# A change to a kernel

A Trainium2 kernel in raw Bass. Each change is traced through the code before it is run; then its result is given, and at the end why.

## The inputs

The reference program's inputs, by name, type and shape:

~~~text
x: float32 [100000, 128]
src: int32 [50000]
dst: int32 [50000]
edge_attr_16: float32 [50000, 16]
edge_weight: float32 [50000]
L0_gnn_lin_w: float32 [3, 128, 128]
L0_gnn_edge_w1: float32 [3, 16, 128]
L0_gnn_edge_b1: float32 [3, 128]
L0_gnn_edge_w2: float32 [3, 128, 128]
L0_gnn_edge_b2: float32 [3, 128]
L0_gnn_bias: float32 [3, 128]
L0_gnn_ln_w: float32 [3, 128]
L0_gnn_ln_b: float32 [3, 128]
L1_gnn_W: float32 [128, 128]
~~~

## The kernel

This version passes the check below. Parts that the changes do not touch are left out, as marked.

~~~python
import concourse.bass as bass
from concourse import mybir
from contextlib import ExitStack
N = 100000
E = 50000
D = 128
DE = 16
LAYERS = 3
P = 128
GT = 4
GROUPS = -(-E // (P * GT))
ITERS = GROUPS // 2
TILES = GROUPS * GT
EP = TILES * P
GE = GT * P
# ... lines 16 to 25 left out
class Count:
    def __init__(self, sem, per=1, credit=None):
        self.sem, self.per = sem, per
        self.credit = 2 * per if credit is None else credit
    def done(self, n, k=None):
        return n * self.per + (self.credit + (self.per if k is None else k))
    def free(self, n):
        return n * self.per + (self.credit - self.per)
def gnn(nc, t):
# ... lines 35 to 37 left out
    with ctx:
        def sb(name, shape, dt=f32):
            return ctx.enter_context(nc.sbuf_tensor(name, shape, dt))
        def ps(name):
            return ctx.enter_context(nc.psum_tensor(name, [P, GE], f32))
        def sem(name):
            return ctx.enter_context(nc.semaphore(name))
        ident = sb("ident", [P, P])
        lin_w = sb("lin_w", [P, LAYERS * D])
        edge_w2 = sb("edge_w2", [P, LAYERS * D])
        edge_w1 = sb("edge_w1", [DE + 1, LAYERS * D])
        out_w = sb("out_w", [P, D])
        ln_w = sb("ln_w", [P, LAYERS * D])
        ln_b = sb("ln_b", [P, LAYERS * D])
        last_bias = sb("last_bias", [P, D])
        carry = sb("carry", [3, LAYERS * D])
# ... lines 54 to 59 left out
        is_tail_b = sb("is_tail_b", [P, TILES])
# ... lines 61 to 68 left out
        tmp_b = sb("tmp_b", [P, TILES])
# ... lines 70 to 73 left out
        src_a = sb("src_a", [P, TILES], i32)
        dst_a = sb("dst_a", [P, TILES], i32)
# ... lines 76 to 83 stand in the diff
        own = sb("own", [P, 2 * TILES])
        src_row_idx = sb("src_row_idx", [P, TILES], i32)
# ... lines 86 to 88 left out
        before = sb("before", [P, GT * GE])
        dis_t = sb("dis_t", [TQ, GT * P])
        first_head = sb("first_head", [TQ, GT])
        first_idx = sb("first_idx", [TQ, GT], i32)
        first_v = sb("first_v", [TQ, GT * D])
# ... lines 94 to 99 stand in the diff
        stage_idx = sb("stage_idx", [P, 2 * GT], i32)
        stage_idx2 = sb("stage_idx2", [P, 2 * GT], i32)
        stage_idx3 = sb("stage_idx3", [P, 2 * GT], i32)
        stage_row = sb("stage_row", [P, 2 * 2 * GT])
        stage_cols = sb("stage_cols", [P, 2 * 4 * GT])
        gat = sb("gat", [P, 2 * GE])
        rows = sb("rows", [P, 2 * GE], i32)
        rows_src = sb("rows_src", [P, 2 * GE], i32)
        attr = sb("attr", [DE + 1, 2 * GE])
        rank3 = sb("rank3", [3, 2 * GE])
        eq = sb("eq", [P, 2 * GE])
        same_src = attr_s
        rT = sb("rT", [P, GE])
# ... lines 113 to 124 stand in the diff
            return psU[q][b % 2][0:rows, (b // 2) * P:(b // 2 + 1) * P]
        def dram(name, shape, dt=f32):
            return nc.dram_tensor(name, shape, dt, kind="Internal").ap()
        node_tab = dram("node_tab", (N, 2))
        attr_d = dram("attr_d", (DE + 1, EP))
# ... lines 130 to 135 left out
        credits_ = sem("credits_")
        loaded = sem("loaded")
        zeroed = sem("zeroed")
        v_zeroed = sem("v_zeroed")
        dve_step = sem("dve_step")
# ... lines 141 to 154 left out
        own_kept = Count(sem("own_kept"))
        x_in = [sem("x_in0"), sem("x_in1")]
        x_based = Count(sem("x_based"))
        base_out = [sem("base_out0"), sem("base_out1")]
        dup_rows = [sem("dup_rows0"), sem("dup_rows1")]
        dup_done = Count(sem("dup_done"))
        idx_ready = sem("idx_ready")
        staged = sem("staged")
        gathered = [sem("gathered0"), sem("gathered1")]
        xd_in = [sem("xd_in0"), sem("xd_in1")]
        x1_out = [sem("x1_out0"), sem("x1_out1")]
        rows_in = [sem("rows_in0"), sem("rows_in1")]
        stored = [sem("stored0"), sem("stored1")]
        var_ready = sem("var_ready")
        root_ready = sem("root_ready")
        sum_var = Count(sem("sum_var"))
        sum_root = Count(sem("sum_root"))
        row_var = Count(sem("row_var"))
        row_root = Count(sem("row_root"))
        normed = Count(sem("normed"))
        g_ready = Count(sem("g_ready"))
        T_done = Count(sem("T_done"))
        hT_ready = Count(sem("hT_ready"))
# ... lines 178 to 183 stand in the diff
        carried = Count(sem("carried"), GT)
        stat_done = Count(sem("stat_done"), GT)
        U_free = Count(sem("U_free"))
        y_ready = Count(sem("y_ready"))
        act_done = Count(sem("act_done"))
        h_ready = Count(sem("h_ready"))
        x1_ready = Count(sem("x1_ready"))
        zz_ready = Count(sem("zz_ready"))
        T2_done = Count(sem("T2_done"))
        zT_ready = Count(sem("zT_ready"))
        V_done = Count(sem("V_done"))
# ... lines 195 to 198 left out
        eqs_ready = Count(sem("eqs_ready"))
        M_done = Count(sem("M_done"))
        m_ready = Count(sem("m_ready"))
        C_done = Count(sem("C_done"))
        c_ready = Count(sem("c_ready"))
        def G(l, i, q):
            return i * 2 + (GROUPS * l + q)
        def cut(buf, q, b, w=P):
            return buf[:, (q * GT + b) * w:(q * GT + b + 1) * w]
        def part(buf, q, w=GE):
            return buf[:, q * w:(q + 1) * w]
        block = ctx.enter_context(nc.Block())
        @block.sync
        def _(sp):
            def load(dst, src):
                sp.dma_start(dst, src).then_inc(loaded, 16)
# ... lines 215 to 224 left out
            load(ew_a[:, :], t["ew_a"])
            load(before[:, :], t["before"])
            load(lin_w[:, :].rearrange("p (l d) -> p l d", l=LAYERS), t["lin_w"].rearrange("l p d -> p l d"))
            load(edge_w2[:, :].rearrange("p (l d) -> p l d", l=LAYERS), t["edge_w2"].rearrange("l p d -> p l d"))
            load(edge_w1[:, :].rearrange("p (l d) -> p l d", l=LAYERS), t["edge_w1"].rearrange("l p d -> p l d"))
# ... lines 230 to 235 stand in the diff
            sp.dma_start(attr_s[:, :], t["attr_t"].rearrange("j (c r) -> (j c) r", c=8)).then_inc(attr_loaded, 16)
            sp.wait_ge(zeroed, 1)
# ... lines 238 to 241 left out
            for l in range(2):
                sp.dma_start(h_tab[l][0:1, :], zeros[0:1, 0:D]).then_inc(stored[l], 16)
# ... lines 244 to 314 left out
        def _(pool):
            steps = [0]
            def hold(s, value):
                if isinstance(value, int):
                    pool.wait_ge(s, value)
                    return
                r = pool.to_reg(value)
                pool.wait_ge(credits_, 1)
                pool.wait_ge(s, r)
# ... lines 324 to 370 left out
            for l in range(LAYERS):
                last = l == LAYERS - 1
                if l:
                    for q in range(2):
                        pool.wait_ge(stored[q], 16 + 16 * ITERS * l)
# ... lines 376 to 381 left out
                def layer(i, first):
                    for q in range(2):
                        n = G(l, i, q)
                        at = i * (-2 * GT) + (GROUPS - 1 - q) * GT
                        hold(T_done.sem, T_done.free(n))
# ... lines 387 to 391 left out
                        pool.tensor_copy(part(stage_idx, q, GT), idx[:, bass.ds(at, GT)]).then_inc(staged, 1)
                        hold(staged, i * 2 + (steps[0] + q + 1))
                        for b in reversed(range(GT)):
                            pool.indirect_dma_start(
                                cut(gat, q, b), None, table[:, :],
                                bass.IndirectOffsetOnAxis(ap=cut(stage_idx, q, b, 1), axis=0),
                                bounds_check=bound, oob_is_err=False).then_inc(gathered[q], 16)
                        if last:
                            for b in range(GT):
                                pool.indirect_dma_start(
# ... lines 402 to 416 stand in the diff
                pool.wait_ge(x1_out[q], 16 * GT * ITERS)
            pool.wait_ge(v_zeroed, 16)
            for j in range(GT):
                pool.indirect_dma_start(
                    first_v[:, j * D:(j + 1) * D], None, v_tab[:, :],
                    bass.IndirectOffsetOnAxis(ap=first_idx[:, j:j + 1], axis=0),
                    bounds_check=tab_bound, oob_is_err=False).then_inc(firsts_in, 16)
            def add_messages(i, first):
                for q in range(2):
                    n = i * 2 + q
                    hold(c_ready.sem, c_ready.done(n))
                    if q or not first:
                        hold(added, n * (16 * GT))
                    pool.tensor_copy(part(stage_idx, 0, GT), add_idx[:, bass.ds(n * GT, GT)]).then_inc(staged, 1)
                    hold(staged, n + (steps[0] + 1))
                    for b in range(GT):
                        pool.indirect_dma_start(
                            out[:, :], bass.IndirectOffsetOnAxis(ap=cut(stage_idx, 0, b, 1), axis=0),
                            cut(ho, q, b), None, bounds_check=out_bound,
                            oob_is_err=True, compute_op=ALU.add).then_inc(added, 16)
            peeled(add_messages)
            pool.wait_ge(added, 16 * GT * GROUPS)
        @block.vector
        def _(dve):
            v = nc.vector
            chain = [0]
            def link(ins):
                chain[0] += 1
# ... lines 445 to 457 stand in the diff
            v.tensor_tensor(tmp_b[:, :], is_head_b[:, :], pos1, ALU.mult)
            link(v.scalar_tensor_tensor(tail_b[:, :], pos1, -FAR, is_tail_b[:, :], ALU.add, ALU.mult))
            link(v.tensor_scalar(tail_b[:, :], tail_b[:, :], FAR, None, ALU.add))
            v.tensor_tensor_scan(head_b[:, :], tmp_b[:, :], tmp_b[:, :], 0.0, ALU.max, ALU.max)
# ... lines 462 to 548 left out
            dve.wait_ge(dup_done.sem, dup_done.done(GROUPS - 1))
# ... lines 550 to 553 left out
            dve.wait_ge(own_kept.sem, own_kept.done(GROUPS - 1))
# ... lines 555 to 557 left out
            v.tensor_scalar(tmp_a[:, :], ow[:, :, 1], 1e-30, None, ALU.max).then_inc(var_ready, 1)
            dve.wait_ge(root_ready, 3)
            link(v.reciprocal(tmp_a[:, :], tmp_a[:, :]))
            link(v.tensor_tensor(cc[:, :, 3], tmp_a[:, :], earlier[:, :], ALU.mult))
            v.engine_nop().then_inc(idx_ready, 1)
# ... lines 563 to 653 stand in the diff
                    n = i * 2 + q
                    dve.wait_ge(m_ready.sem, m_ready.free(n))
                    v.tensor_copy(part(stage_cols, q, 4 * GT),
                                  cols_out[:, bass.ds(n * (4 * GT), 4 * GT)]).then_inc(dve_step, 1)
                    dve.wait_ge(dve_step, n + (start + 1))
                    dve.wait_ge(v_loaded[q], i * 48 + 48)
                    dve.wait_ge(C_done.sem, C_done.free(n))
# ... lines 661 to 668 left out
        def _(act):
            a = nc.scalar
            act.wait_ge(credits_, 1)
# ... lines 672 to 675 left out
            a.activation(sc[:, 2:3], mv[:, 1:2], ACT.Sqrt, bias=eps[:, :]).then_inc(root_ready, 1)
            with act.Fori(0, ITERS) as i:
                for q in range(2):
                    act.wait_ge(own_in[q], i * (16 * GT) + 16 * GT)
                    a.copy(own[:, bass.ds((i * 2 + q) * (2 * GT), 2 * GT)],
# ... lines 681 to 741 stand in the diff
                for q in range(2):
                    n = i * 2 + q
                    act.wait_ge(M_done.sem, M_done.done(n))
                    for b in range(GT):
                        c = (q * GT + b) * 4 + 3
                        ins = a.activation(z[:, b * P:(b + 1) * P], psZ[:, b * P:(b + 1) * P], ACT.Copy,
                                           scale=stage_cols[:, c:c + 1])
                    ins.then_inc(m_ready.sem, 1)
                    act.wait_ge(C_done.sem, C_done.done(n))
                    act.wait_ge(staged, n + 2 * ITERS * (2 + LAYERS))
                    a.copy(part(ho, q), psT[:, :]).then_inc(c_ready.sem, 1)
        @block.tensor
# ... lines 754 to 760 stand in the diff
            pe.wait_ge(seam_up, 2)
            T.matmul(psS[:, 2 * P:2 * P + 1], seam_row[0:1, 2 * P:3 * P], ident[0:1, 0:1], start=True, stop=True)
            T.matmul(psS[:, 2 * P + 1:2 * P + 2], seam_row[0:1, 3 * P:4 * P], ident[0:1, 0:1],
                     start=True, stop=True).then_inc(seam_down, 1)
            pe.wait_ge(turned_loaded, 16 * (GT + 1))
# ... lines 766 to 826 stand in the diff
                    pe.wait_ge(v_loaded[q], i * 48 + 48)
# ... lines 828 to 855 left out
    prev, after = np.concatenate([none, dst_p[:-1]]), np.concatenate([dst_p[1:], none])
# ... lines 857 to 859 left out
    before = (c[None, None, :] < (c.reshape(GT, P).T)[:, :, None]).astype(np.float32).reshape(P, GT * GE)
# ... lines 861 to 883 left out
~~~

## The check

Each version is built for the chip and then run in the instruction-level simulator with its race detector on. The run must end, and the outputs must be finite and agree with the reference within bounds. A version can fail by a data race, a semaphore race, a deadlock, NaN or inf, wrong values, a read of memory that it has not written, or a refusal by the build. The simulator fills memory that was never written with NaN and refuses most reads of bytes that still belong to an earlier tile.

## Change 1, to the kernel above

~~~diff
--- before.py
+++ after.py
@@ -76,8 +76,8 @@
         dst_a_prev = sb("dst_a_prev", [P, TILES], i32)
         dump_a = sb("dump_a", [P, TILES])
         ew_a = sb("ew_a", [P, TILES])
-        is_head_a = sb("is_head_a", [P, TILES])
-        tmp_a = sb("tmp_a", [P, TILES])
+        is_head_a = is_tail_b
+        tmp_a = tmp_b
         src_f = sb("src_f", [P, TILES])
         cols = sb("cols", [P, TILES * 4])
         cols_out = sb("cols_out", [P, TILES * 4])
@@ -94,6 +94,7 @@
         attr_s = sb("attr_s", [P, EP // 8])
         root_s = sb("root_s", [P, EP // 8])
         y, ho, x1, v_in, zz = (root_s[:, k * 2 * GE:(k + 1) * 2 * GE] for k in range(5))
+        zT = root_s[:, 10 * GE:11 * GE]
         xin = sb("xin", [P, 2 * CW])
         xout = sb("xout", [P, 2 * CW])
         base = sb("base", [P, D])
@@ -113,12 +114,18 @@
         hT = sb("hT", [P, GE])
         z = sb("z", [P, GE])
         xd = sb("xd", [P, 2 * GE])
+        z2 = sb("z2", [P, GE])
+        ln_cols = sb("ln_cols", [P, 2 * LAYERS])
         stats = sb("stats", [P, GT * 6])
+        rstats = sb("rstats", [P, GT * 6])
+        rmv = sb("rmv", [P, 2 * GT * 2])
+        rsc = sb("rsc", [P, 2 * GT * 2])
         mv = sb("mv", [P, 2 * GT * 2])
         sc = sb("sc", [P, 2 * GT * 2])
         eps = sb("eps", [P, 1])
         junk = root_s[:, 0:GT * GE]
         psT, psR, psZ = (ps(n) for n in ("psT", "psR", "psZ"))
+        psH = ps("psH")
         psS = psZ
         psU = [[ps("psU00"), ps("psU01")], [ps("psU10"), ps("psU11")]]
         def sums(q, b, rows=P):
@@ -178,6 +185,7 @@
         R_done = Count(sem("R_done"))
         rT_ready = Count(sem("rT_ready"))
         Z_done = Count(sem("Z_done"))
+        zr_ready = Count(sem("zr_ready"))
         z_ready = Count(sem("z_ready"))
         eq_ready = Count(sem("eq_ready"))
         U_done = Count(sem("U_done"), GT)
@@ -230,6 +238,9 @@
             load(out_w[:, :], t["out_w"])
             load(ln_w[:, :], t["ln_w"].rearrange("(o l) d -> o (l d)", o=1).broadcast_to([P, LAYERS * D]))
             load(ln_b[:, :], t["ln_b"].rearrange("(o l) d -> o (l d)", o=1).broadcast_to([P, LAYERS * D]))
+            with nc.allow_non_contiguous_dma(reason="six columns"):
+                load(ln_cols[:, 0:LAYERS], t["ln_w"].rearrange("l d -> d l"))
+                load(ln_cols[:, LAYERS:2 * LAYERS], t["ln_b"].rearrange("l d -> d l"))
             load(last_bias[:, :], t["bias"][LAYERS - 1:LAYERS, :].broadcast_to([P, D]))
             load(carry[1:2, :], t["bias"].rearrange("(o l) d -> o (l d)", o=1))
             load(carry[2:3, :], t["edge_b2"].rearrange("(o l) d -> o (l d)", o=1))
@@ -402,15 +413,18 @@
                                     cut(xd, q, b), None, t["x"][:, :],
                                     bass.IndirectOffsetOnAxis(ap=cut(stage_idx2, q, b, 1), axis=0),
                                     bounds_check=node_bound, oob_is_err=False).then_inc(xd_in[q], 16)
-                    if last:
-                        for q in range(2):
-                            hold(x1_ready.sem, x1_ready.done(i * 2 + q))
-                            for b in range(GT):
-                                pool.indirect_dma_start(
-                                    out[:, :], bass.IndirectOffsetOnAxis(ap=cut(stage_idx3, q, b, 1), axis=0),
-                                    cut(x1, q, b), None, bounds_check=node_bound,
-                                    oob_is_err=False).then_inc(x1_out[q], 16)
+                        if last and (q or not first):
+                            send_x1(*((i, 0) if q else (i - 1, 1)))
+                def send_x1(i, q):
+                    hold(x1_ready.sem, x1_ready.done(i * 2 + q))
+                    for b in range(GT):
+                        pool.indirect_dma_start(
+                            out[:, :], bass.IndirectOffsetOnAxis(ap=cut(stage_idx3, q, b, 1), axis=0),
+                            cut(x1, q, b), None, bounds_check=node_bound,
+                            oob_is_err=False).then_inc(x1_out[q], 16)
                 peeled(layer)
+                if last:
+                    send_x1(ITERS - 1, 1)
                 steps[0] += 2 * ITERS
             for q in range(2):
                 pool.wait_ge(stored[q], 16 + 16 * ITERS * LAYERS)
@@ -445,13 +459,13 @@
                 ins.then_inc(dve_step, 1)
                 dve.wait_ge(dve_step, chain[0])
             for c in (sum_var, sum_root, row_var, row_root, own_kept, x_based, dup_done, normed, g_ready, T_done, hT_ready, R_done, rT_ready,
-                      Z_done, z_ready, eq_ready, U_done, carried, stat_done, U_free, y_ready, act_done, h_ready,
+                      Z_done, zr_ready, z_ready, eq_ready, U_done, carried, stat_done, U_free, y_ready, act_done, h_ready,
                       x1_ready, zz_ready, T2_done, zT_ready, V_done, eqs_ready, M_done, m_ready, C_done,
                       c_ready):
                 dve.sem_inc(c.sem, c.credit)
             dve.sem_inc(credits_, 1)
             v.memset(eps[:, :], LN_EPS)
-            dve.wait_ge(loaded, 16 * 22)
+            dve.wait_ge(loaded, 16 * 24)
             pos1, tile0, tile1 = (pos_b[:, k * TILES:(k + 1) * TILES] for k in range(3))
             v.tensor_tensor(is_head_b[:, :], dst_b[:, :], dst_b_prev[:, :], ALU.not_equal)
             link(v.tensor_tensor(is_tail_b[:, :], dst_b[:, :], dst_b_next[:, :], ALU.not_equal))
@@ -563,91 +577,144 @@
             for l in range(LAYERS):
                 first, last = l == 0, l == LAYERS - 1
                 LW = slice(l * D, (l + 1) * D)
-                K = 6 if first or last else 3
-                start = chain[0]
-                with dve.Fori(0, ITERS) as i:
-                    for q in range(2):
-                        n = G(l, i, q)
-                        k = [0]
-                        def step(ins, alone=False):
-                            k[0] += 1
-                            ins.then_inc(dve_step, 1)
-                            value = i * (2 * K) + (start + q * K + k[0])
-                            if alone:
-                                value = dve.to_reg(value)
-                                dve.wait_ge(credits_, 1)
-                            dve.wait_ge(dve_step, value)
-                        def stc(c):
-                            return part(stage_cols, q, 4 * GT).rearrange("p (b k) -> p b k", k=4)[:, :, c]
-                        def col(buf, b, c, w):
-                            return buf[:, q * w * GT + b * w + c:q * w * GT + b * w + c + 1]
-                        m2 = part(mv, q, 2 * GT).rearrange("p (b k) -> p b k", k=2)
-                        s2 = part(sc, q, 2 * GT).rearrange("p (b k) -> p b k", k=2)
-                        dve.wait_ge(act_done.sem, act_done.free(n))
-                        step(v.tensor_copy(part(stage_cols, q, 4 * GT),
-                                           cols[:, bass.ds(i * (-8 * GT) + (GROUPS - 1 - q) * (4 * GT), 4 * GT)]))
-                        if first:
-                            dve.wait_ge(gathered[q], i * (16 * GT) + 16 * GT)
-                            for b in range(GT):
-                                ins = v.bn_stats(stats[:, 6 * b:6 * b + 6], cut(gat, q, b))
-                            step(ins, alone=True)
-                            for b in range(GT):
-                                ins = v.bn_aggr(m2[:, b, :], stats[:, 6 * b:6 * b + 6])
-                            ins.then_inc(row_var.sem, 1)
-                            dve.wait_ge(row_root.sem, row_root.done(n))
-                            step(v.reciprocal(s2[:, :, 0], s2[:, :, 0]))
-                            step(v.tensor_tensor(s2[:, :, 0], s2[:, :, 0], stc(3), ALU.mult))
-                            v.scalar_tensor_tensor(s2[:, :, 1], m2[:, :, 0], -1.0, s2[:, :, 0],
-                                                   ALU.mult, ALU.mult).then_inc(normed.sem, 1)
+                start, k = [chain[0]], [0]
+                K = (14, 8, 16)[l]
+                def step(ins, i, alone=False):
+                    k[0] += 1
+                    ins.then_inc(dve_step, 1)
+                    settle(dve_step, i * K + (start[0] + k[0]), alone)
+                def settle(s, value, alone=True):
+                    if alone and not isinstance(value, int):
+                        value = dve.to_reg(value)
+                        dve.wait_ge(credits_, 1)
+                    dve.wait_ge(s, value)
+                def mvs(q):
+                    return part(mv, q, 2 * GT).rearrange("p (b k) -> p b k", k=2)
+                def scs(q):
+                    return part(sc, q, 2 * GT).rearrange("p (b k) -> p b k", k=2)
+                def stc(q, c):
+                    return part(stage_cols, q, 4 * GT).rearrange("p (b k) -> p b k", k=4)[:, :, c]
+                def col(buf, q, b, c, w):
+                    at = (q * GT + b) * w + c
+                    return buf[:, at:at + 1]
+                def row_stats(buf, q, at, i):
+                    r = part(rmv, q, 2 * GT).rearrange("p (b k) -> p b k", k=2)
+                    for b in range(GT):
+                        ins = v.bn_stats(rstats[:, 6 * b:6 * b + 6], cut(buf, q, b))
+                    step(ins, i, alone=True)
+                    for b in range(GT):
+                        ins = v.bn_aggr(r[:, b, :], rstats[:, 6 * b:6 * b + 6])
+                    ins.then_inc(row_var.sem, 1)
+                def row_scales(q, at, done, extra, i):
+                    r = part(rmv, q, 2 * GT).rearrange("p (b k) -> p b k", k=2)
+                    s2 = part(rsc, q, 2 * GT).rearrange("p (b k) -> p b k", k=2)
+                    dve.wait_ge(row_root.sem, row_root.done(at))
+                    step(v.reciprocal(s2[:, :, 0], s2[:, :, 0]), i)
+                    if extra is not None:
+                        step(v.tensor_tensor(s2[:, :, 0], s2[:, :, 0], extra, ALU.mult), i)
+                    v.scalar_tensor_tensor(s2[:, :, 1], r[:, :, 0], -1.0, s2[:, :, 0],
+                                           ALU.mult, ALU.mult).then_inc(done.sem, 1)
+                def norm_stats(i, q, i0):
+                    dve.wait_ge(g_ready.sem, g_ready.free(G(l, i, q)))
+                    dve.wait_ge(gathered[q], i * (16 * GT) + 16 * GT)
+                    row_stats(gat, q, None, i0)
+                def norm_scales(i, q, i0):
+                    at = i * (-4 * 2 * GT) + (GROUPS - 1 - q) * (4 * GT)
+                    dis_src = cols[:, bass.ds(at, 4 * GT)].rearrange("p (b k) -> p b k", k=4)[:, :, 3]
+                    row_scales(q, G(l, i, q), normed, dis_src, i0)
+                def columns(i, q, i0):
+                    dve.wait_ge(act_done.sem, act_done.free(G(l, i, q)))
+                    step(v.tensor_copy(part(stage_cols, q, 4 * GT),
+                                       cols[:, bass.ds(i * (-8 * GT) + (GROUPS - 1 - q) * (4 * GT), 4 * GT)]), i0)
+                def equal(i, q, bs):
+                    n = G(l, i, q)
+                    if bs[0] == GT - 1:
                         dve.wait_ge(rows_in[q], i * 48 + (48 * (ITERS * l + 1)))
                         dve.wait_ge(U_done.sem, U_done.free(n))
-                        for b in range(GT):
-                            ins = v.tensor_scalar(cut(eq, q, b), cut(rows, q, b), col(stage_cols, b, 0, 4),
-                                                  None, ALU.is_equal)
+                    for b in bs:
+                        ins = v.tensor_scalar(cut(eq, q, b), cut(rows, q, b), col(stage_cols, q, b, 0, 4),
+                                              None, ALU.is_equal)
+                    if bs[-1] == 0:
                         ins.then_inc(eq_ready.sem, 1)
-                        if first:
-                            dve.wait_ge(g_ready.sem, g_ready.done(n))
-                        for s, b in enumerate(reversed(range(GT))):
-                            dve.wait_ge(U_done.sem, U_done.done(n, s + 1))
-                            v.tensor_copy(carry[0:1, LW], sums(q, b, 1)).then_inc(carried.sem, 1)
-                            ins = v.bn_stats(stats[:, 6 * b:6 * b + 6], sums(q, b))
-                            ins.then_inc(stat_done.sem, 1)
-                        all_stats = dve.to_reg(stat_done.done(n))
-                        dve.wait_ge(credits_, 1)
-                        dve.wait_ge(stat_done.sem, all_stats)
-                        for b in range(GT):
-                            ins = v.bn_aggr(m2[:, b, :], stats[:, 6 * b:6 * b + 6])
-                        step(ins)
-                        v.tensor_tensor(s2[:, :, 0], m2[:, :, 1], stc(2), ALU.mult).then_inc(sum_var.sem, 1)
-                        dve.wait_ge(sum_root.sem, sum_root.done(n))
-                        step(v.reciprocal(s2[:, :, 0], s2[:, :, 0]))
-                        v.tensor_tensor(s2[:, :, 0], s2[:, :, 0], stc(1), ALU.mult)
-                        for b in range(GT):
-                            ins = v.scalar_tensor_tensor(cut(y, q, b), sums(q, b),
-                                                         col(mv, b, 0, 2), ln_w[:, LW], ALU.subtract, ALU.mult)
-                        ins.then_inc(U_free.sem, 1)
-                        dve.wait_ge(U_free.sem, U_free.done(n))
-                        for b in range(GT):
-                            ins = v.scalar_tensor_tensor(cut(y, q, b), cut(y, q, b), col(sc, b, 0, 2),
-                                                         ln_b[:, LW], ALU.mult, ALU.add)
-                        ins.then_inc(y_ready.sem, 1)
-                        if last:
-                            m = i * 2 + q
-                            dve.wait_ge(h_ready.sem, h_ready.done(m))
-                            dve.wait_ge(xd_in[q], i * (16 * GT) + 16 * GT)
-                            step(v.tensor_tensor(part(x1, q), part(xd, q), part(y, q), ALU.add))
-                            for b in range(GT):
-                                ins = v.bn_stats(stats[:, 6 * b:6 * b + 6], cut(x1, q, b))
-                            step(ins, alone=True)
-                            for b in range(GT):
-                                ins = v.bn_aggr(m2[:, b, :], stats[:, 6 * b:6 * b + 6])
-                            ins.then_inc(row_var.sem, 1)
-                            dve.wait_ge(row_root.sem, row_root.done(m + GROUPS))
-                            step(v.reciprocal(s2[:, :, 0], s2[:, :, 0]))
-                            v.scalar_tensor_tensor(s2[:, :, 1], m2[:, :, 0], -1.0, s2[:, :, 0],
-                                                   ALU.mult, ALU.mult).then_inc(x1_ready.sem, 1)
-                        assert k[0] == K, (l, k[0])
-                chain[0] += K * 2 * ITERS
+                def join(i, q):
+                    n = G(l, i, q)
+                    dve.wait_ge(zr_ready.sem, zr_ready.done(n))
+                    for b in reversed(range(GT)):
+                        zb = z[:, b * P:(b + 1) * P]
+                        ins = v.scalar_tensor_tensor(z2[:, b * P:(b + 1) * P], psH[:, b * P:(b + 1) * P],
+                                                     col(stage_cols, q, b, 3, 4), zb, ALU.mult, ALU.add)
+                    ins.then_inc(z_ready.sem, 1)
+                def take(i, q, s):
+                    b = GT - 1 - s
+                    dve.wait_ge(U_done.sem, U_done.done(G(l, i, q), s + 1))
+                    v.tensor_copy(carry[0:1, LW], sums(q, b, 1)).then_inc(carried.sem, 1)
+                    v.bn_stats(stats[:, 6 * b:6 * b + 6], sums(q, b)).then_inc(stat_done.sem, 1)
+                def finish(i, q, i0):
+                    n = G(l, i, q)
+                    m2, s2 = mvs(q), scs(q)
+                    settle(stat_done.sem, stat_done.done(n))
+                    for b in range(GT):
+                        ins = v.bn_aggr(m2[:, b, :], stats[:, 6 * b:6 * b + 6])
+                    step(ins, i0)
+                    v.tensor_tensor(s2[:, :, 0], m2[:, :, 1], stc(q, 2), ALU.mult).then_inc(sum_var.sem, 1)
+                    dve.wait_ge(sum_root.sem, sum_root.done(n))
+                    step(v.reciprocal(s2[:, :, 0], s2[:, :, 0]), i0)
+                    step(v.tensor_tensor(s2[:, :, 0], s2[:, :, 0], stc(q, 1), ALU.mult), i0)
+                    if not last:
+                        v.scalar_tensor_tensor(s2[:, :, 1], m2[:, :, 0], -1.0, s2[:, :, 0],
+                                               ALU.mult, ALU.mult).then_inc(y_ready.sem, 1)
+                        return
+                    for b in range(GT):
+                        ins = v.scalar_tensor_tensor(cut(y, q, b), sums(q, b), col(mv, q, b, 0, 2),
+                                                     ln_w[:, LW], ALU.subtract, ALU.mult)
+                    ins.then_inc(U_free.sem, 1)
+                    dve.wait_ge(U_free.sem, U_free.done(n))
+                    for b in range(GT):
+                        ins = v.scalar_tensor_tensor(cut(y, q, b), cut(y, q, b), col(sc, q, b, 0, 2),
+                                                     ln_b[:, LW], ALU.mult, ALU.add)
+                    step(ins, i0)
+                    dve.wait_ge(xd_in[q], i * (16 * GT) + 16 * GT)
+                    dve.wait_ge(zz_ready.sem, zz_ready.free(i * 2 + q))
+                    step(v.scalar_tensor_tensor(part(x1, q), part(y, q), 0.0, part(xd, q), ALU.max, ALU.add), i0)
+                    row_stats(x1, q, None, i0)
+                    row_scales(q, i * 2 + (GROUPS + q), x1_ready, None, i0)
+                def one(i, q, more, more2):
+                    nx = (i, 1) if q == 0 else (i + 1, 0)
+                    if more:
+                        columns(*nx, i)
+                    take(i, q, 0)
+                    if more:
+                        equal(*nx, (3, 2))
+                    take(i, q, 1)
+                    if more:
+                        equal(*nx, (1, 0))
+                    if first and more2:
+                        norm_stats(i + 1, q, i)
+                    take(i, q, 2)
+                    if more and not first:
+                        join(*nx)
+                    take(i, q, 3)
+                    if first and more2:
+                        norm_scales(i + 1, q, i)
+                    finish(i, q, i)
+                if first:
+                    for q in range(2):
+                        norm_stats(0, q, 0)
+                        norm_scales(0, q, 0)
+                columns(0, 0, 0)
+                equal(0, 0, (3, 2, 1, 0))
+                if not first:
+                    join(0, 0)
+                start[0] += k[0]
+                k[0] = 0
+                with dve.Fori(0, ITERS - 1) as i:
+                    for q in range(2):
+                        one(i, q, True, True)
+                assert k[0] == K, (l, k[0])
+                k[0] = 0
+                one(ITERS - 1, 0, True, False)
+                one(ITERS - 1, 1, False, False)
+                chain[0] = start[0] + K * (ITERS - 1) + k[0]
             start = chain[0]
             with dve.Fori(0, ITERS) as i:
                 for q in range(2):
@@ -681,61 +748,115 @@
                            part(stage_row, q, 2 * GT)).then_inc(own_kept.sem, 1)
             act.wait_ge(var_ready, 3)
             a.activation(tmp_a[:, :], tmp_a[:, :], ACT.Sqrt).then_inc(root_ready, 1)
-            def roots(done, var, q):
-                s = part(sc, q, 2 * GT).rearrange("p (b k) -> p b k", k=2)[:, :, 0]
+            def roots(done, to, var, q):
+                s = part(to, q, 2 * GT).rearrange("p (b k) -> p b k", k=2)[:, :, 0]
                 a.activation(s, var, ACT.Sqrt, bias=eps[:, :]).then_inc(done.sem, 1)
+            def second(buf, q, c):
+                return part(buf, q, 2 * GT).rearrange("p (b k) -> p b k", k=2)[:, :, c]
             for l in range(LAYERS):
                 first, last = l == 0, l == LAYERS - 1
                 table = v_tab if last else h_tab[l]
-                with act.Fori(0, ITERS) as i:
+                def norm_root(i, q):
+                    act.wait_ge(row_var.sem, row_var.done(G(l, i, q)))
+                    roots(row_root, rsc, second(rmv, q, 1), q)
+                def norm(i, q):
+                    act.wait_ge(normed.sem, normed.done(G(l, i, q)))
+                    for b in range(GT):
+                        c = (q * GT + b) * 2
+                        ins = a.activation(cut(gat, q, b), cut(gat, q, b), ACT.Relu,
+                                           bias=rsc[:, c + 1:c + 2], scale=rsc[:, c:c + 1])
+                    ins.then_inc(g_ready.sem, 1)
+                def turned(i, q):
+                    act.wait_ge(T_done.sem, T_done.done(G(l, i, q)))
+                    if first:
+                        a.copy(hT[:, :], psT[:, :]).then_inc(hT_ready.sem, 1)
+                    else:
+                        a.activation(hT[:, :], psT[:, :], ACT.Relu, bias=ln_cols[:, LAYERS + l - 1:LAYERS + l],
+                                     scale=ln_cols[:, l - 1:l]).then_inc(hT_ready.sem, 1)
+                def mlp(i, q):
+                    act.wait_ge(R_done.sem, R_done.done(G(l, i, q)))
+                    a.activation(rT[:, :], psR[:, :], ACT.Relu).then_inc(rT_ready.sem, 1)
+                def keep_z(i, q):
+                    n = G(l, i, q)
+                    act.wait_ge(Z_done.sem, Z_done.done(n))
+                    if first:
+                        a.copy(z2[:, :], psZ[:, :]).then_inc(z_ready.sem, 1)
+                    else:
+                        act.wait_ge(z_ready.sem, z_ready.done(n) - 1)
+                        a.copy(z[:, :], psZ[:, :]).then_inc(zr_ready.sem, 1)
+                def store(i, q):
+                    act.wait_ge(act_done.sem, act_done.done(G(l, i, q)))
+                    act.dma_start(
+                        table[1:EP + 1, :].rearrange("(c p) d -> p c d", p=P)[
+                            :, bass.ds(i * (-2 * GT) + (GROUPS - 1 - q) * GT, GT), :],
+                        part(ho, q).rearrange("p (b d) -> p b d", b=GT)).then_inc(stored[q], 16)
+                def sum_roots(i, q):
+                    act.wait_ge(sum_var.sem, sum_var.done(G(l, i, q)))
+                    roots(sum_root, sc, second(sc, q, 0), q)
+                def keep_normed(i, q):
+                    act.wait_ge(y_ready.sem, y_ready.done(G(l, i, q)))
+                    act.wait_ge(stored[q], i * 16 + (16 + 16 * ITERS * l))
+                    for b in range(GT):
+                        c = (q * GT + b) * 2
+                        ins = a.activation(cut(ho, q, b), sums(q, b), ACT.Identity,
+                                           bias=sc[:, c + 1:c + 2], scale=sc[:, c:c + 1])
+                    ins.then_inc(act_done.sem, 1)
+                    store(i, q)
+                def x1_root(i, q):
+                    act.wait_ge(row_var.sem, row_var.done(i * 2 + (GROUPS + q)))
+                    roots(row_root, rsc, second(rmv, q, 1), q)
+                def x1_norm(i, q):
+                    act.wait_ge(x1_ready.sem, x1_ready.done(i * 2 + q))
+                    act.wait_ge(T2_done.sem, T2_done.done(i * 2 + q) - 1)
+                    for b in range(GT):
+                        c = (q * GT + b) * 2
+                        ins = a.activation(zz[:, b * P:(b + 1) * P], cut(x1, q, b), ACT.Relu,
+                                           bias=rsc[:, c + 1:c + 2], scale=rsc[:, c:c + 1])
+                    ins.then_inc(zz_ready.sem, 1)
+                def keep_v(i, q):
+                    m = i * 2 + q
+                    act.wait_ge(T2_done.sem, T2_done.done(m))
+                    a.copy(zT[:, :], psT[:, :]).then_inc(zT_ready.sem, 1)
+                    act.wait_ge(V_done.sem, V_done.done(m))
+                    act.wait_ge(stored[q], i * 16 + (16 + 16 * ITERS * l))
+                    a.copy(part(ho, q), psR[:, :]).then_inc(act_done.sem, 1)
+                    store(i, q)
+                def one(i, q, more, more2, back=True):
+                    nx = (i, 1) if q == 0 else (i + 1, 0)
+                    before = (i, 0) if q == 1 else (i - 1, 1)
+                    if last and back:
+                        keep_v(*before)
+                    if more:
+                        turned(*nx)
+                        mlp(*nx)
+                        if first and more2:
+                            norm_root(i + 1, q)
+                        keep_z(*nx)
+                    sum_roots(i, q)
+                    if not last:
+                        keep_normed(i, q)
+                    if first and more2:
+                        norm(i + 1, q)
+                    if last:
+                        x1_root(i, q)
+                        x1_norm(i, q)
+                if first:
                     for q in range(2):
-                        n = G(l, i, q)
-                        m = i * 2 + q
-                        if first:
-                            act.wait_ge(row_var.sem, row_var.done(n))
-                            roots(row_root, part(mv, q, 2 * GT).rearrange("p (b k) -> p b k", k=2)[:, :, 1], q)
-                            act.wait_ge(normed.sem, normed.done(n))
-                            for b in range(GT):
-                                c = (q * GT + b) * 2
-                                ins = a.activation(cut(gat, q, b), cut(gat, q, b), ACT.Relu,
-                                                   bias=sc[:, c + 1:c + 2], scale=sc[:, c:c + 1])
-                            ins.then_inc(g_ready.sem, 1)
-                        act.wait_ge(T_done.sem, T_done.done(n))
-                        a.copy(hT[:, :], psT[:, :]).then_inc(hT_ready.sem, 1)
-                        act.wait_ge(R_done.sem, R_done.done(n))
-                        a.activation(rT[:, :], psR[:, :], ACT.Relu).then_inc(rT_ready.sem, 1)
-                        act.wait_ge(Z_done.sem, Z_done.done(n))
-                        a.copy(z[:, :], psZ[:, :]).then_inc(z_ready.sem, 1)
-                        act.wait_ge(sum_var.sem, sum_var.done(n))
-                        roots(sum_root, part(sc, q, 2 * GT).rearrange("p (b k) -> p b k", k=2)[:, :, 0], q)
-                        act.wait_ge(y_ready.sem, y_ready.done(n))
-                        act.wait_ge(stored[q], i * 16 + (16 + 16 * ITERS * l))
-                        if not last:
-                            for b in range(GT):
-                                c = (q * GT + b) * 4
-                                ins = a.activation(cut(ho, q, b), cut(y, q, b), ACT.Relu,
-                                                   scale=stage_cols[:, c + 1:c + 2])
-                            ins.then_inc(act_done.sem, 1)
-                            act.wait_ge(act_done.sem, act_done.done(n))
-                        else:
-                            a.activation(part(y, q), part(y, q), ACT.Relu).then_inc(h_ready.sem, 1)
-                            act.wait_ge(row_var.sem, row_var.done(m + GROUPS))
-                            roots(row_root, part(mv, q, 2 * GT).rearrange("p (b k) -> p b k", k=2)[:, :, 1], q)
-                            act.wait_ge(x1_ready.sem, x1_ready.done(m))
-                            for b in range(GT):
-                                c = (q * GT + b) * 2
-                                ins = a.activation(zz[:, b * P:(b + 1) * P], cut(x1, q, b), ACT.Relu,
-                                                   bias=sc[:, c + 1:c + 2], scale=sc[:, c:c + 1])
-                            ins.then_inc(zz_ready.sem, 1)
-                            act.wait_ge(T2_done.sem, T2_done.done(m))
-                            a.copy(hT[:, :], psT[:, :]).then_inc(zT_ready.sem, 1)
-                            act.wait_ge(V_done.sem, V_done.done(m))
-                            a.copy(part(ho, q), psR[:, :]).then_inc(act_done.sem, 1)
-                            act.wait_ge(act_done.sem, act_done.done(n))
-                        act.dma_start(
-                            table[1:EP + 1, :].rearrange("(c p) d -> p c d", p=P)[
-                                :, bass.ds(i * (-2 * GT) + (GROUPS - 1 - q) * GT, GT), :],
-                            part(ho, q).rearrange("p (b d) -> p b d", b=GT)).then_inc(stored[q], 16)
+                        norm_root(0, q)
+                        norm(0, q)
+                turned(0, 0)
+                mlp(0, 0)
+                keep_z(0, 0)
+                if last:
+                    one(0, 0, True, True, back=False)
+                    one(0, 1, True, True)
+                with act.Fori(1 if last else 0, ITERS - 1) as i:
+                    for q in range(2):
+                        one(i, q, True, True)
+                one(ITERS - 1, 0, True, False)
+                one(ITERS - 1, 1, False, False)
+                if last:
+                    keep_v(ITERS - 1, 1)
             for q in range(2):
                 act.wait_ge(stored[q], 16 + 16 * ITERS * LAYERS)
             with act.Fori(0, ITERS) as i:
@@ -754,7 +875,7 @@
         def _(pe):
             T = nc.tensor
             pe.wait_ge(credits_, 1)
-            pe.wait_ge(loaded, 16 * 22)
+            pe.wait_ge(loaded, 16 * 24)
             pe.wait_ge(seam_up, 1)
             T.transpose(psS[0:1, 0:P], seam[:, 0:1], ident[:, :])
             T.transpose(psS[0:1, P:2 * P], seam[:, 1:2], ident[:, :]).then_inc(seam_flat, 1)
@@ -766,61 +887,111 @@
             for j in range(GT):
                 ins = T.transpose(psR[:, j * TQ:(j + 1) * TQ], dis_t[:, j * P:(j + 1) * P], ident[0:TQ, 0:TQ])
             ins.then_inc(dis_turned, 1)
+            pe.wait_ge(idx_ready, 1)
             for l in range(LAYERS):
                 first, last = l == 0, l == LAYERS - 1
                 LW = slice(l * D, (l + 1) * D)
-                if first:
-                    pe.wait_ge(idx_ready, 1)
-                with pe.Fori(0, ITERS) as i:
-                    for q in range(2):
-                        n = G(l, i, q)
-                        m = i * 2 + q
-                        if first:
-                            pe.wait_ge(g_ready.sem, g_ready.done(n))
-                        else:
-                            pe.wait_ge(gathered[q], i * (16 * GT) + (16 * GT * (ITERS * l + 1)))
-                        pe.wait_ge(hT_ready.sem, hT_ready.done(n) - 1)
-                        if last:
-                            pe.wait_ge(zT_ready.sem, zT_ready.done(m) - 1)
-                        for b in range(GT):
-                            ins = T.transpose(psT[:, b * P:(b + 1) * P], cut(gat, q, b), ident[:, :])
-                        ins.then_inc(T_done.sem, 1)
-                        pe.wait_ge(rows_in[q], i * 48 + (48 * (ITERS * l + 1)))
-                        pe.wait_ge(rT_ready.sem, rT_ready.done(n) - 1)
-                        if last:
-                            pe.wait_ge(act_done.sem, act_done.done(n) - 1)
-                        pe.wait_ge(credits_, 1)
-                        T.matmul(psR[:, :], edge_w1[:, LW], part(attr, q), start=True, stop=True).then_inc(R_done.sem, 1)
+                def turn(i, q):
+                    n = G(l, i, q)
+                    if first:
+                        pe.wait_ge(g_ready.sem, g_ready.done(n))
+                    else:
+                        pe.wait_ge(gathered[q], i * (16 * GT) + (16 * GT * (ITERS * l + 1)))
+                    pe.wait_ge(hT_ready.sem, hT_ready.done(n) - 1)
+                    for b in range(GT):
+                        ins = T.transpose(psT[:, b * P:(b + 1) * P], cut(gat, q, b), ident[:, :])
+                    ins.then_inc(T_done.sem, 1)
+                def mlp(i, q):
+                    n = G(l, i, q)
+                    pe.wait_ge(rT_ready.sem, rT_ready.done(n) - 1)
+                    rows = i * 48 + (48 * (ITERS * l + 1))
+                    rows = rows if isinstance(rows, int) else pe.to_reg(rows)
+                    pe.wait_ge(credits_, 1)
+                    pe.wait_ge(rows_in[q], rows)
+                    T.matmul(psR[:, :], edge_w1[:, LW], part(attr, q), start=True, stop=True).then_inc(R_done.sem, 1)
+                def per_edge(i, q, bs):
+                    n = G(l, i, q)
+                    if bs[0] == GT - 1:
                         pe.wait_ge(hT_ready.sem, hT_ready.done(n))
                         pe.wait_ge(rT_ready.sem, rT_ready.done(n))
                         pe.wait_ge(z_ready.sem, z_ready.done(n) - 1)
-                        for b in range(GT):
-                            zb = psZ[:, b * P:(b + 1) * P]
-                            T.matmul(zb, hT[:, b * P:(b + 1) * P], lin_w[:, LW], start=True, stop=False)
-                            ins = T.matmul(zb, rT[:, b * P:(b + 1) * P], edge_w2[:, LW], start=False, stop=True)
+                        if not first:
+                            pe.wait_ge(zr_ready.sem, zr_ready.done(n) - 1)
+                    for b in bs:
+                        zb = psZ[:, b * P:(b + 1) * P]
+                        hb = zb if first else psH[:, b * P:(b + 1) * P]
+                        T.matmul(hb, hT[:, b * P:(b + 1) * P], lin_w[:, LW], start=True, stop=not first)
+                        ins = T.matmul(zb, rT[:, b * P:(b + 1) * P], edge_w2[:, LW], start=not first, stop=True)
+                    if bs[-1] == 0:
                         ins.then_inc(Z_done.sem, 1)
+                def tile_sum(i, q, s):
+                    n, b = G(l, i, q), GT - 1 - s
+                    if s == 0:
                         pe.wait_ge(z_ready.sem, z_ready.done(n))
                         pe.wait_ge(eq_ready.sem, eq_ready.done(n))
-                        pe.wait_ge(U_free.sem, U_free.free(n))
-                        for s, b in enumerate(reversed(range(GT))):
-                            ub = sums(q, b)
-                            if s >= 2:
-                                pe.wait_ge(stat_done.sem, stat_done.done(n, s - 1))
-                            T.matmul(ub, cut(eq, q, b), z[:, b * P:(b + 1) * P], start=True, stop=False)
-                            pe.wait_ge(credits_, 1)
-                            pe.wait_ge(carried.sem, carried.done(n, s))
-                            T.matmul(ub, rank3[:, (q * GT + b) * P:(q * GT + b + 1) * P], carry[:, LW],
-                                     start=False, stop=True).then_inc(U_done.sem, 1)
                         if last:
-                            pe.wait_ge(zz_ready.sem, zz_ready.done(m))
-                            for b in range(GT):
-                                ins = T.transpose(psT[:, b * P:(b + 1) * P], zz[:, b * P:(b + 1) * P], ident[:, :])
-                            ins.then_inc(T2_done.sem, 1)
-                            pe.wait_ge(zT_ready.sem, zT_ready.done(m))
-                            for b in range(GT):
-                                ins = T.matmul(psR[:, b * P:(b + 1) * P], hT[:, b * P:(b + 1) * P], out_w[:, :],
-                                               start=True, stop=True)
-                            ins.then_inc(V_done.sem, 1)
+                            pe.wait_ge(U_free.sem, U_free.free(n))
+                        else:
+                            pe.wait_ge(act_done.sem, act_done.free(n))
+                    if s >= 2:
+                        pe.wait_ge(stat_done.sem, stat_done.done(n, s - 1))
+                    T.matmul(sums(q, b), cut(eq, q, b), z2[:, b * P:(b + 1) * P], start=True, stop=False)
+                def tile_carry(i, q, s):
+                    n, b = G(l, i, q), GT - 1 - s
+                    value = carried.done(n, s)
+                    value = value if isinstance(value, int) else pe.to_reg(value)
+                    pe.wait_ge(credits_, 1)
+                    pe.wait_ge(carried.sem, value)
+                    T.matmul(sums(q, b), rank3[:, (q * GT + b) * P:(q * GT + b + 1) * P], carry[:, LW],
+                             start=False, stop=True).then_inc(U_done.sem, 1)
+                def turn_x1(i, q):
+                    pe.wait_ge(zz_ready.sem, zz_ready.done(i * 2 + q))
+                    for b in range(GT):
+                        ins = T.transpose(psT[:, b * P:(b + 1) * P], zz[:, b * P:(b + 1) * P], ident[:, :])
+                    ins.then_inc(T2_done.sem, 1)
+                def make_v(i, q):
+                    pe.wait_ge(zT_ready.sem, zT_ready.done(i * 2 + q))
+                    for b in range(GT):
+                        ins = T.matmul(psR[:, b * P:(b + 1) * P], zT[:, b * P:(b + 1) * P], out_w[:, :],
+                                       start=True, stop=True)
+                    ins.then_inc(V_done.sem, 1)
+                def one(i, q, more, back=True):
+                    nx = (i, 1) if q == 0 else (i + 1, 0)
+                    before = (i, 0) if q == 1 else (i - 1, 1)
+                    tile_sum(i, q, 0)
+                    tile_carry(i, q, 0)
+                    tile_sum(i, q, 1)
+                    if last and back:
+                        turn_x1(*before)
+                        make_v(*before)
+                        pe.wait_ge(zT_ready.sem, zT_ready.done(before[0] * 2 + before[1]))
+                        pe.wait_ge(act_done.sem, act_done.done(G(l, *before)))
+                    if more:
+                        turn(*nx)
+                        mlp(*nx)
+                    tile_carry(i, q, 1)
+                    tile_sum(i, q, 2)
+                    if more:
+                        per_edge(*nx, (3, 2))
+                    tile_carry(i, q, 2)
+                    tile_sum(i, q, 3)
+                    if more:
+                        per_edge(*nx, (1, 0))
+                    tile_carry(i, q, 3)
+                turn(0, 0)
+                mlp(0, 0)
+                per_edge(0, 0, (3, 2, 1, 0))
+                if last:
+                    one(0, 0, True, back=False)
+                    one(0, 1, True)
+                with pe.Fori(1 if last else 0, ITERS - 1) as i:
+                    for q in range(2):
+                        one(i, q, True)
+                one(ITERS - 1, 0, True)
+                one(ITERS - 1, 1, False)
+                if last:
+                    turn_x1(ITERS - 1, 1)
+                    make_v(ITERS - 1, 1)
             with pe.Fori(0, ITERS) as i:
                 for q in range(2):
                     n = i * 2 + q
~~~

### Trace

1. Hunks in order.
- `is_head_a`/`tmp_a` become aliases of `is_tail_b`/`tmp_b`.
- `zT` is a slice of `root_s`.
- New `z2`, `ln_cols`, `rstats`, `rmv`, `rsc`, and PSUM `psH`.
- New semaphore count `zr_ready`.
- Two more loads, so the printed waits on `loaded` go from 22 to 24.
- Pool: `send_x1` is delayed by one group.
- DVE: credit list gains `zr_ready`; the layer body is pipelined with prologue and peeled tail.
- ACT: same pipelining; `ho` is made straight from `sums`; LayerNorm weights move to `turned`.
- PE: same pipelining; for layers 1 and 2 the `lin_w` product goes to `psH`.

2. Sizes. GROUPS = ceil(50000/512) = 98, ITERS = 49, TILES = 392, EP = 50176, so `root_s` has 6272 columns. `zT` ends at 11*512 = 5632, past `zz`, which ends at 5120. It fits and overlaps none of the five slices. SBUF per partition: +2048+24+96+64+64 = 2296 bytes, −3136 for the two dropped buffers, so it shrinks. PSUM: psT, psR, psZ, psH and four psU make eight 2 KiB banks, exactly the eight available.

3. Does the `is_head_a`/`is_tail_b` alias clobber a live value? The printed reads of `is_tail_b` end at `tail_b`'s scalar_tensor_tensor. Where `is_head_a` is written is left out, so this stays open.

4. Operand legality of `join`: in0 is `psH` (PSUM), in1 is `z` (SBUF), output is `z2` (SBUF), with a [P,1] SBUF scalar. The Trainium skill's PSUM page allows one PSUM tensor input to VectorE, so it is legal. `ln_cols` is a [128,3] load twice; PE waits for 16*24, and ACT's first use follows `T_done` from PE.

5. DVE step counts. Layer 0 per group: columns 1, norm_stats 1, norm_scales 2, finish 3, total 7, twice 14. Layer 1: 1+3 = 4, twice 8. Layer 2: 1+3+1+1+1+1 = 8, twice 16. `K = (14, 8, 16)[l]` agrees. The loop has 48 trips and the tail uses i = 48, so `i*K + start + k` continues correctly.

6. Bank order in layer 0. PE `tile_sum` s=0 is b=3 in bank 1, s=1 is b=2 in bank 0, s=2 is b=1 in bank 1. Before s=2, `stat_done.done(n, 1)` means DVE has finished b=3; before s=3, b=2 is finished. Between `tile_sum` and `tile_carry` the interposed work goes to psT, psR and psZ only, so no `start=True` clears the open sum's bits. ACT reads `sums(q, b)` after `y_ready`, and PE returns to that q only at `act_done.free(n)`. This ordering closes.

7. Is `z2` overwritten while PE still reads it? In layer 0, ACT copies to `z2` after `Z_done(n+1)`, whose increment is on `per_edge(*nx, (1, 0))`, issued after `tile_sum(i, q, 3)`. The TensorE page states that matmuls start and complete in program order, so the read is over.

8. `rsc`/`rmv` reuse: `g_ready.free(n)` = n+1 needs group n−2 normalised, which is `done(n-2)` = n+1. `rstats` is rewritten only after a `row_root` wait that follows the previous bn_aggr. Both hold.

9. Layer 0 progress, n=0. DVE makes norms for groups 0 and 1; PE turns, runs mlp and per_edge; ACT copies `z2` and increments `z_ready` to 3. `tile_sum` waits `z_ready.done(0)` = 3: met. A middle group n=50: `z_ready.done(50)` = 53, count 2+51 = 53: met. The last, n=97: 100, met. Layer 0's printed waits can complete.

10. Now the new count, `zr_ready`. It is declared `Count(sem("zr_ready"))`, so per = 1 and credit = 2. DVE adds the credit: value 2. Its only other increment is in `keep_z`:
`if first: a.copy(z2[:, :], psZ[:, :]).then_inc(z_ready.sem, 1)`
`else: ... a.copy(z[:, :], psZ[:, :]).then_inc(zr_ready.sem, 1)`.
Layer 0 takes the first branch for all 98 groups, so after layer 0 the value is still 2. The name is new, hence unchanged left-out lines cannot raise it.

11. What do the waiters ask for? `G(l, i, q)` is `i * 2 + (GROUPS * l + q)`, so layer 1's first group has n = 98. PE prologue `per_edge(0, 0, (3, 2, 1, 0))` with not first:
`pe.wait_ge(zr_ready.sem, zr_ready.done(n) - 1)` asks for 98+2+1−1 = 100. The value is 2.

12. Could another increment arrive? ACT's `keep_z(0, 0)` for layer 1 first waits `Z_done.done(98)` = 101. `Z_done` is incremented at the end of that same `per_edge` and stands at 2+98 = 100. So ACT waits for PE and PE waits for ACT. DVE's `join(0, 0)` asks for `zr_ready.done(98)` = 101 and also stops. Even if PE had passed, one increment would give only 3, well short of DVE's 101. No engine moves: a permanent hang at the first group of layer 1.

13. Is the same pattern elsewhere? `U_free` is now incremented only in layer 2's `finish`, after the `if not last: ... return`. Layer 2's `tile_sum` waits `U_free.free(196)` = 197 with the value at 2. This is a second hang, behind the first. `row_var` for x1 uses `i * 2 + (GROUPS + q)`, which fits 98 layer-0 increments. `T2_done`, `zT_ready` and `zz_ready` count from m, without layer offset, and match.

14. Last-layer interleave for m: DVE `columns(m+1)` needs `act_done(m-1)`. PE reaches `turn_x1(m-1)` after `tile_sum(m,1)`, needing only carried values of earlier groups, so this part is not circular.

15. Weighing. The `zr_ready` shortfall is certain on every schedule and is met at n = 98, before the `U_free` one. The unseen part of the setup alias is the only earlier possibility, and nothing printed shows it going wrong. The forecast is a deadlock on entering layer 1, with PE at 100 against 2.

Verdict before the run: it deadlocks (chance of passing: 3 in 100).

### Result

The version deadlocked.

~~~text
DeadlockException: Deadlock detected!
simulate(): machine quiescent with 41 timeline(s) still parked — deadlock:
  core 0 I-1450: parked on SemWait { wait: SyncWait { sync_type: semaphore, id: 156, ant_name: Some("zr_ready"), wait_mode: sem_ge_imm, wait_value: Some(101), wait_reg: None }, receive_overhead_ns: 7 }
  core 0 I-2324: parked on SemWait { wait: SyncWait { sync_type: semaphore, id: 155, ant_name: Some("Z_done"), wait_mode: sem_ge_imm, wait_value: Some(101), wait_reg: None }, receive_overhead_ns: 4 }
  core 0 I-2927: parked on SemWait { wait: SyncWait { sync_type: semaphore, id: 156, ant_name: Some("zr_ready"), wait_mode: sem_ge_imm, wait_value: Some(100), wait_reg: None }, receive_overhead_ns: 29 }
[cut]
~~~

## Trying a fix

Steps 10 to 12 found this fault: in the cut message I-2927 asks `zr_ready` for 100, I-1450 asks it for 101, and I-2324 asks `Z_done` for 101. Both `zr_ready` waits need layer 1 as origin; step 13's `U_free` waits need layer 2.

~~~diff
--- before.py
+++ after.py
@@ -638,6 +638,5 @@
                         ins.then_inc(eq_ready.sem, 1)
                 def join(i, q):
-                    n = G(l, i, q)
-                    dve.wait_ge(zr_ready.sem, zr_ready.done(n))
+                    dve.wait_ge(zr_ready.sem, zr_ready.done(G(l - 1, i, q)))
                     for b in reversed(range(GT)):
                         zb = z[:, b * P:(b + 1) * P]
@@ -669,5 +668,5 @@
                                                      ln_w[:, LW], ALU.subtract, ALU.mult)
                     ins.then_inc(U_free.sem, 1)
-                    dve.wait_ge(U_free.sem, U_free.done(n))
+                    dve.wait_ge(U_free.sem, U_free.done(i * 2 + q))
                     for b in range(GT):
                         ins = v.scalar_tensor_tensor(cut(y, q, b), cut(y, q, b), col(sc, q, b, 0, 2),
@@ -917,5 +916,5 @@
                         pe.wait_ge(z_ready.sem, z_ready.done(n) - 1)
                         if not first:
-                            pe.wait_ge(zr_ready.sem, zr_ready.done(n) - 1)
+                            pe.wait_ge(zr_ready.sem, zr_ready.done(G(l - 1, i, q)) - 1)
                     for b in bs:
                         zb = psZ[:, b * P:(b + 1) * P]
@@ -931,5 +930,5 @@
                         pe.wait_ge(eq_ready.sem, eq_ready.done(n))
                         if last:
-                            pe.wait_ge(U_free.sem, U_free.free(n))
+                            pe.wait_ge(U_free.sem, U_free.free(i * 2 + q))
                         else:
                             pe.wait_ge(act_done.sem, act_done.free(n))
~~~

At layer 1's first group PE now asks `zr_ready` for 2, the credit, and DVE for 3, which `keep_z` supplies. In layer 2 PE asks `U_free` for 1 and DVE for 3 after its own increment. Reuse of `psU` across that boundary is ordered through `act_done`, `stored` and `gathered`. The risk is a fault in layers 1 and 2, which had never run, or a wait in a left-out line; both seem less likely than a pass. Chance of passing: 77 in 100.

The patched version passed the check.

The run confirms both index corrections together; no run tested the two `U_free` lines alone, and the patched version was not run on a chip. The patch cures the fault: each edited wait stays, and nothing of the change is given up. The forecast's "layers 1 and 2, which had never run" is too strong: PE had run layer 1's `turn(0, 0)` and `mlp(0, 0)`, which stand before the blocked `per_edge`.

## Why change 1 failed

The rule that decides is in `Count`: `done` and `free` multiply the index by `per`, so they fit only an index that counts the full sets of `per` increments made before the group. `G(l, i, q)` counts 98 groups per layer, so it suits only a semaphore raised in each group of all earlier layers.

Before the change that held: `zr_ready` did not exist, and `U_free` was raised once per group in all three layers.

A chip would hang too (not run): its waits need the same values, and the Trainium skill's page on debugging hangs lists unsatisfiable semaphore waits as a cause.

The trace in hindsight. The verdict before the run was right, by the true cause; steps 10 to 12 decided it, and their numbers recount correctly.

Step 14 is false in "needing only carried values of earlier groups". To reach `turn_x1(m-1)`, PE also waits for `z_ready.done(n)`, `eq_ready.done(n)` and `U_free.free(n)`, and inside it for `zz_ready`. Still no cycle: DVE makes the first two in the previous slot, before `finish`.

Step 13's second fault is real in the code, but no run showed it by itself; the patched version has it repaired.

Step 3 rested on left-out lines. The patched version leaves the alias alone and passes, so the check found no fault there.

To carry over. When a counted semaphore is added, or its increments are moved under a condition, compare the index in each wait with the number of sets of `per` increments made before that group, at the first group of each layer in which the wait applies.
